# A change to a kernel

A Trainium2 kernel in raw Bass. Each change is traced through the code before it is run; then its result is given, and at the end why.

## The inputs

The reference program's inputs, by name, type and shape:

~~~text
x: float32 [6250, 128]
src: int32 [200000]
dst: int32 [200000]
edge_attr_128: float32 [200000, 128]
L0_gnn_W: float32 [128, 128]
L0_gnn_att_src: float32 [4, 32]
L0_gnn_att_dst: float32 [4, 32]
L0_gnn_bias: float32 [128]
L1_gnn_We: float32 [128, 128]
L1_gnn_be: float32 [128]
L1_gnn_W1: float32 [256, 128]
L1_gnn_b1: float32 [128]
L1_gnn_W2: float32 [128, 128]
L1_gnn_b2: float32 [128]
~~~

## The kernel

This version passes the check below. Parts that the changes do not touch are left out, as marked.

~~~python
import concourse.bass as bass
from concourse import mybir
from contextlib import ExitStack
FP32 = mybir.dt.float32
INT32 = mybir.dt.int32
BF16 = mybir.dt.bfloat16
ALU = mybir.AluOpType
ACT = mybir.ActivationFunctionType
AX = mybir.AxisListType
N = 6250
E = 200000
C = 128
# ... lines 13 to 16 left out
NP = 125
NT = N // NP
SPLIT = 112
J = 16
GE = 128 * J
NG = -(-E // GE)
# ... lines 23 to 28 stand in the diff
BIG = 1e30
FAR = 1e6
NX = 48
assert NX >= N // WIN and NX % 2 == 0
DUMMY = N
TAB = C + H + 1
TW = TAB + H
# ... lines 36 to 40 left out
ST = TAB + C
def gnn_kernel(nc, x, src, dst, attr, W, att_src, att_dst, bias0, We, be, W1, b1, W2, b2, out):
    ctx = ExitStack()
    with ctx:
        def sb(name, shape, dt=FP32):
            return ctx.enter_context(nc.sbuf_tensor(name, shape, dt))
# ... lines 47 to 50 left out
        table0 = dram("table0", [N, TAB])
        table1 = dram("table1", [N, C])
        dlogit = dram("dlogit", [NPAD, DL])
        peak = dram("peak", [NPAD, H])
        sums0 = dram("sums0", [NPAD, ST])
# ... lines 56 to 61 stand in the diff
        o = 2 * J * TAB
        AT = [big[:, o + b * J * C:o + (b + 1) * J * C].rearrange("p (j c) -> p j c", c=C) for b in range(2)]
        o += 2 * J * C
        SEL = [big[:, o + b * J * WIN:o + (b + 1) * J * WIN].rearrange("p (j w) -> p j w", w=WIN)
               for b in range(2)]
        assert o + 2 * J * WIN <= NT * ST
# ... lines 68 to 74 left out
        dsti = sb("dsti", [128, NG, J], INT32)
        dd = sb("dd", [128, NG, J])
        drel = sb("drel", [128, NG, J])
        cont = sb("cont", [128, NG, J])
        isl = sb("isl", [128, NG, J])
        cin = sb("cin", [128, NG])
        thru = sb("thru", [128, NG])
# ... lines 82 to 88 left out
        before = sb("before", [128, NG])
# ... lines 90 to 100 left out
        ident = sb("ident", [128, 128])
# ... lines 102 to 105 left out
        wcat = sb("wcat", [128, TW])
# ... lines 107 to 114 left out
        bes = sb("bes", [128, 1])
        beb = sb("beb", [128, 128])
# ... lines 117 to 121 left out
        stat = sb("stat", [128, NT, 6])
        lnw = sb("lnw", [128, 4, NT])
        rstd = sb("rstd", [128, NT])
        nmr = sb("nmr", [128, NT])
        epsc = sb("epsc", [128, 1])
        rden = sb("rden", [128, NT, H])
        hb = [sb(f"hb{b}", [128, 2, 128]) for b in range(2)]
        hT = [sb(f"hT{b}", [128, 2, 128]) for b in range(2)]
# ... lines 130 to 171 left out
        pv = [bank(f"pv{b}") for b in range(2)]
        pa = [bank(f"pa{b}") for b in range(2)]
        pt = [bank(f"pt{b}") for b in range(2)]
# ... lines 175 to 182 left out
        sumV = [pv[b][:, 0:TAB] for b in range(2)]
        sumA = [pv[b][:, TAB:ST] for b in range(2)]
        sums = [pv[b][:, 0:ST] for b in range(2)]
        finT = pa[1][:, 0:2 * C]
        finY = pa[1][:, 256:256 + C]
        ptH = [pt[b][:, :].bitcast(BF16) for b in range(2)]
        wps = pm[:, 400:400 + H * J].rearrange("p (j c) -> p j c", c=H)
        S = {}
        def s(name):
# ... lines 192 to 200 stand in the diff
            mnew_b nu_b node_b fd_b fold_b sttr stcp look lin_b lre_b zs_b zm_b w_b wp_b vw_b am_b vm_b
            ms_b mt_b merged
            sum_in den_r o_n o_b o_r x1_done ln2 y_ready tab1_done tab1_out zpad
            ext ext_cols ext_mm ext_done drx_b drx2_b rank_b sp_turn tab0_out dl_done sum1_out newton fin x1_f xw_load nmr_f h_f ftr_f ht_f ym_f y_f xb_f xb_out y_out gaps fin_turn zt_f zu_f zy_f zo_f xr_load z_out thru_c selh_b pkf_b pr_b pk1_b pk2_b mgs_b sh0_b sr_b sh1_b sh2_b lks_b dl thru4_b chain beb_done i20 i21 g20 g21 sel2 vm2 z_load z_add z_store g2_started
# ... lines 205 to 208 left out
        def nodes(ap, width_from, width_to):
            return ap[0:N, width_from:width_to].rearrange("(p t) c -> p t c", t=NT)
        def after(eng, sm, n, lag=0):
            if isinstance(n, int) and n - lag < 0:
                return
            eng.wait_ge(sm, n + (1 - lag))
        def after_dma(eng, sm, count):
            if isinstance(count, int) and count <= 0:
                return
            eng.wait_ge(sm, count * 16)
        def pairs(eng, body, first, count, peel_last=False):
            lo = first
            if first == 0:
                for b in range(2):
                    body(b, b, 0)
                lo = 1
            hi = first + count - (1 if peel_last else 0)
            with eng.Fori(lo, hi) as it:
                for b in range(2):
                    body(it * 2 + b, b, it)
            if peel_last:
                for b in range(2):
                    body(2 * hi + b, b, hi)
# ... lines 232 to 235 left out
            with eng.Fori(NG // 2, NG // 2 + NX // 2) as it:
                for b in range(2):
                    body(it * 2 + b, b, it)
        def extra(eng, what, n, most):
# ... lines 240 to 247 stand in the diff
                sp.dma_start(attm[h * F:(h + 1) * F, h:h + 1],
                             att_src[h, :].rearrange("(f a) -> f a", a=1)).then_inc(s("consts_in"), 16)
                sp.dma_start(attm[h * F:(h + 1) * F, H + 1 + h:H + 2 + h],
                             att_dst[h, :].rearrange("(f a) -> f a", a=1)).then_inc(s("consts_in"), 16)
            sp.dma_start(wes[:, :], We).then_inc(s("consts_in"), 16)
            sp.dma_start(w1a[:, :], W1[0:C, :]).then_inc(s("consts_in"), 16)
            sp.dma_start(w1b[:, :], W1[C:2 * C, :]).then_inc(s("consts_in"), 16)
            sp.dma_start(w2s[:, :], W2).then_inc(s("consts_in"), 16)
            sp.dma_start(bes[:, :], be.rearrange("(p a) -> p a", a=1)).then_inc(s("consts_in"), 16)
            sp.dma_start(b1s[:, :], b1.rearrange("(p a) -> p a", a=1)).then_inc(s("consts_in"), 16)
            sp.dma_start(b0s[:, :], bias0.rearrange("(a n) -> a n", a=1).to_broadcast([128, C]))\
                .then_inc(s("consts_in"), 16)
            sp.dma_start(b2s[:, :], b2.rearrange("(a n) -> a n", a=1).to_broadcast([128, C]))\
                .then_inc(s("consts_in"), 16)
            sp.dma_start(dsti[:, 0:NG - 1, :],
                         dst[0:(NG - 1) * GE].rearrange("(g p j) -> p g j", p=128, j=J))\
                .then_inc(s("idx_dst"), 16)
            sp.dma_start(dsti[:, NG - 1, :], dst[LAST:E].rearrange("(p j) -> p j", j=J))\
                .then_inc(s("idx_dst"), 16)
            sp.wait_ge(s("pad_z"), 1)
            pads = NPAD - N
            zero = init[:, H:H + 1]
            for ap, wd in ((dlogit, DL), (peak, H), (sums0, ST), (sums1, C)):
                rows = ap[N:NPAD, :].rearrange("(p q) c -> p (q c)", p=75)
                n_el = pads // 75 * wd
                done = 0
                while done < n_el:
# ... lines 275 to 284 stand in the diff
                    sp.dma_start(nodes(ap, to, to + wd)[lo:hi], tab[lo:hi, :, frm:frm + wd])\
                        .then_inc(s("tab_out"), 16)
                sp.dma_start(nodes(sums0, C, ST)[lo:hi],
                             init[lo:hi, :].rearrange("p (a c) -> p a c", a=1).to_broadcast([hi - lo, NT, ST - C]))\
                    .then_inc(s("tab_out"), 16)
            def load_edges(n, b, it, start):
                after_dma(sp, s(f"gat{b}"), it * J)
                sp.sem_inc(s("sp_turn"), 1)
                sp.dma_start(idx[b][:, :], src[bass.DynSlice(start, GE)].rearrange("(p j) -> p j", j=J))\
                    .then_inc(s(f"idx{b}"), 16)
                after(sp, s("am_b"), n, 2)
                sp.dma_start(AT[b], attr[bass.DynSlice(start, GE), :].rearrange("(p j) c -> p j c", j=J))\
                    .then_inc(s(f"attr{b}"), 16)
            def load_peak(n, b, base):
                after_dma(sp, s("m_store"), n)
                sp.dma_start(newold[b][:, 1, :], peak[bass.DynSlice(base, WIN), :]).then_inc(s("st_load"), 16)
                sp.dma_start(node[b][:, 0:DL], dlogit[bass.DynSlice(base, WIN), :]).then_inc(s("st_load"), 16)
            def store_peak(n, b, base):
                after(sp, s("mnew_b"), n)
                sp.dma_start(peak[bass.DynSlice(base, WIN), :], newold[b][:, 0, :]).then_inc(s("m_store"), 16)
            def load_sums(n, base, is_extra=False):
# ... lines 306 to 308 left out
                sp.dma_start(state[:, :], sums0[bass.DynSlice(base, WIN), :]).then_inc(s("s_load"), 16)
                if not is_extra:
                    after(sp, s("x1_f"), n, 1)
                    sp.dma_start(fxw[:, :], x[bass.DynSlice(base, WIN), :]).then_inc(s("xw_load"), 16)
            def store_sums(n, base):
                after(sp, s("merged"), n)
                sp.dma_start(sums0[bass.DynSlice(base, WIN), :], state[:, :]).then_inc(s("s_store"), 16)
            def store_residual(n, base):
                after_dma(sp, s("xb_out"), n)
                after(sp, s("xb_f"), n)
                sp.dma_start(resid[bass.DynSlice(base, WIN), :], fxb[:, :]).then_inc(s("xb_out"), 16)
            def store_projected(n, base):
                sp.wait_ge(s("y_out"), n * 32 + 16)
                after(sp, s("y_f"), n)
                sp.dma_start(table1[bass.DynSlice(base, WIN), :], fy[:, :]).then_inc(s("y_out"), 16)
                sp.dma_start(sums1[bass.DynSlice(base, WIN), :], fy[:, :]).then_inc(s("y_out"), 16)
# ... lines 325 to 328 left out
            sp.wait_ge(s("pad_out"), 16 * PADS)
            sp.wait_ge(s("tab_out"), 16 * 8)
            def base_of(g):
                return sp.value_load(basei[0:1, bass.DynSlice(g, 1)], min_val=0, max_val=TOP)
            def item(n, b, it):
                base = base_of(n)
                load_peak(n, b, base)
                before_first = isinstance(n, int) and n == 0
# ... lines 337 to 340 left out
                if not isinstance(n, int) or n + 2 < NG - 1:
# ... lines 342 to 347 left out
                if not (isinstance(n, int) and n < 2):
# ... lines 349 to 373 left out
            with sp.If(uncovered(sp) > 0):
                extra_pairs(sp, extra_item)
                for lo, hi in ((0, SPLIT), (SPLIT, NP)):
                    sp.dma_start(allsum[lo:hi], nodes(sums0, 0, ST)[lo:hi]).then_inc(s("sum_in"), 16)
                sp.wait_ge(s("tab1_done"), 1)
                for ap, written in ((table1, "tab1_out"), (sums1, "sum1_out")):
                    for lo, hi in ((0, SPLIT), (SPLIT, NP)):
                        sp.dma_start(nodes(ap, 0, C)[lo:hi], tab[lo:hi, :, 0:C]).then_inc(s(written), 16)
# ... lines 382 to 384 left out
            def load_idx(n, b, it, start):
                after_dma(sp, s(f"g2{b}"), it * J)
                sp.sem_inc(s("sp_turn"), 1)
                sp.dma_start(idx[b][:, :], src[bass.DynSlice(start, GE)].rearrange("(p j) -> p j", j=J))\
                    .then_inc(s(f"i2{b}"), 16)
            def load_z(n, base, is_extra=False):
# ... lines 391 to 393 left out
                sp.dma_start(state[:, 0:C], sums1[bass.DynSlice(base, WIN), :]).then_inc(s("z_load"), 16)
                if not is_extra:
                    after(sp, s("zo_f"), n, 1)
                    sp.dma_start(fxw[:, :], resid[bass.DynSlice(base, WIN), :]).then_inc(s("xr_load"), 16)
            def store_z(n, base):
                after(sp, s("z_add"), n)
                sp.dma_start(sums1[bass.DynSlice(base, WIN), :], state[:, 0:C]).then_inc(s("z_store"), 16)
            for b in range(2):
                load_idx(b, b, 0, b * GE)
            def item2(n, b, it):
                if not isinstance(n, int) or n + 2 < NG - 1:
# ... lines 405 to 412 left out
                sp.dma_start(out[bass.DynSlice(base, WIN), :], fy[:, :]).then_inc(s("z_out"), 16)
# ... lines 414 to 429 left out
            with sp.If(uncovered(sp) > 0):
                extra_pairs(sp, extra_item2)
                for lo, hi in ((0, SPLIT), (SPLIT, NP)):
                    sp.dma_start(zin[lo:hi], nodes(sums1, 0, C)[lo:hi]).then_inc(s("z_in"), 16)
                sp.wait_ge(s("zc_o"), NT)
                for lo, hi in ((0, SPLIT), (SPLIT, NP)):
                    sp.dma_start(nodes(out, 0, C)[lo:hi], tab[lo:hi, :, 0:C]).then_inc(s("out_w"), 16)
                sp.wait_ge(s("out_w"), 32)
                sp.sem_inc(s("sp_turn"), 1)
# ... lines 439 to 444 stand in the diff
            pool.wait_ge(s("pool_c"), 3)
            pool.iota(iotaf[:, :], [[1, 128]], base=0, channel_multiplier=0,
                      allow_small_or_imprecise_dtypes=True).then_inc(s("pad_z"), 1)
# ... lines 448 to 451 left out
            tiles = [(ident, 0, 1, [[-1, 128]]), (shp, 1, 1, [[-1, 128]]), (shn, -1, 1, [[-1, 128]]),
                     (pick[0], 0, 1, [[0, 128]]), (pick[1], -127, 1, [[0, 128]]), (pick[2], -DUP, 1, [[0, 128]])]
# ... lines 454 to 457 left out
            pool.memset(tails[:, :], -BIG).then_inc(s("pool_c"), 1)
            pool.wait_ge(s("pool_c"), 12)
            for tl, base, cm, pat in tiles:
                pool.affine_select(out=tl[:, :], in_=tl[:, :], compare_op=ALU.not_equal, fill=1.0,
                                   base=base, pattern=pat, channel_multiplier=cm).then_inc(s("pool_c"), 1)
            for c, base in ((0, 0), (1, -127)):
# ... lines 464 to 469 stand in the diff
                for j in range(J):
                    if n is not None and j % QUART == 0 and not (isinstance(n, int) and n < 2):
                        pool.wait_ge(s("vm_b"), n * 4 + (j // QUART - 7))
                        pool.sem_inc(s(started), 1)
                    pool.indirect_dma_start(
# ... lines 475 to 481 stand in the diff
            with pool.If(uncovered(pool) > 0):
                extra_pairs(pool, item)
                pool.wait_ge(s("tab1_out"), 32)
# ... lines 485 to 489 left out
            pairs(pool, item2, 0, NG // 2)
# ... lines 491 to 494 left out
        def _(act):
            def a(out_, in_, func, name, **kw):
                return nc.scalar.activation(out_, in_, func, **kw).then_inc(s(name), 1)
            act.wait_ge(s("pad_z"), 1)
            a(iotap, iotaf[:, :], ACT.Copy, "iota_p")
            act.wait_ge(s("pool_c"), 20)
            a(identH[:, :], ident[:, :], ACT.Copy, "iota_p")
            act.wait_ge(s("w_t"), 2)
            a(wT[:, :], pt[0][:, 0:128], ACT.Copy, "w_tc")
            a(weT[:, :], pt[0][:, 128:256], ACT.Copy, "w_tc")
            act.wait_ge(s("w_aux"), 3)
            a(wcat[:, C:TW], pt[1][:, 0:2 * H + 1], ACT.Copy, "w_auxc")
            a(wew[:, :], pt[1][:, 128:256], ACT.Copy, "w_auxc")
            a(bew[:, :], pt[1][:, 256:384], ACT.Copy, "w_auxc")
            def standard_deviation(k):
                act.wait_ge(s("ln_a"), k)
                a(lnw[0:NP, 1, :], lnw[0:NP, 0, :], ACT.Sqrt, "ln_sq", bias=epsc[0:NP, 0:1])
            def normalised(t, b, k, lag_name):
                a(hb[b][0:NP, 0, :], xs[0:NP, bass.DynSlice(t, 1), :].rearrange("p a c -> p (a c)"),
                  ACT.Relu, "h_ready", scale=rstd[0:NP, bass.DynSlice(t, 1)],
# ... lines 515 to 524 stand in the diff
            def evacuate_window(m):
                after(act, s("ftr_f"), m)
                a(fhT[:, :], finT, ACT.Copy, "ht_f")
            def item(n, b, it, is_extra=False):
                finish_before = not is_extra and not (isinstance(n, int) and n == 0)
# ... lines 530 to 533 left out
                if not (isinstance(n, int) and n == 0):
# ... lines 535 to 546 left out
                a(V[b][:, :, C:C + H], lre[:, :, :], ACT.Exp, "w_b")
                if finish_before:
                    evacuate_window(n - 1)
            pairs(act, item, 0, NG // 2)
# ... lines 551 to 557 stand in the diff
                  ACT.Copy, "y_ready")
            with act.If(uncovered(act) > 0):
                extra_pairs(act, lambda n, b, it: item(n, b, it, True))
                standard_deviation(2)
                act.wait_ge(s("ln_b"), 2)
                pairs(act, node1, 0, NT // 2)
            def item2(n, b, it):
                after(act, s("zt_f"), n)
                a(fhT[:, 0:C], pt[0][:, 0:WIN], ACT.Relu, "zu_f", bias=b1s[:, 0:1])
            pairs(act, item2, 0, NG // 2)
            def node2(t, b, it):
                after(act, s("zc_t"), t, 2)
                a(hb[b][0:NP, 0, :], zin[0:NP, bass.DynSlice(t, 1), :].rearrange("p a c -> p (a c)"),
                  ACT.Copy, "zc_r")
                after(act, s("zc_t"), t)
                a(hT[b][:, 0, 0:NP], pt[b][:, 0:NP], ACT.Relu, "zc_u", bias=b1s[:, 0:1])
            with act.If(uncovered(act) > 0):
                act.wait_ge(s("z_in"), 32)
                pairs(act, node2, 0, NT // 2)
        @block.tensor
        def _(pe):
            pe.wait_ge(s("pool_c"), 20)
            pe.wait_ge(s("consts_in"), 16 * CONSTS)
            nc.tensor.transpose(pt[0][:, 0:128], wcat[:, 0:C], ident[:, :]).then_inc(s("w_t"), 1)
            nc.tensor.transpose(pt[0][:, 128:256], wes[:, :], ident[:, :]).then_inc(s("w_t"), 1)
            pe.wait_ge(s("w_tc"), 2)
            nc.tensor.matmul(pt[1][:, 0:2 * H + 1], wT[:, :], attm[:, :], start=True, stop=True)\
                .then_inc(s("w_aux"), 1)
            nc.tensor.matmul(pt[1][:, 128:256], weT[:, :], w1b[:, :], start=True, stop=True)\
                .then_inc(s("w_aux"), 1)
            pe.wait_ge(s("beb_done"), 1)
# ... lines 589 to 606 stand in the diff
            nc.tensor.matmul(pa[0][:, 128:128 + NG], shn[:, :], dd[:, :, 0], start=True, stop=True)\
                .then_inc(s("shifted"), 1)
            nc.tensor.matmul(pa[0][:, 256:256 + NG - 1], pick[0][:, :], dd[:, 0:NG - 1, 0], start=True, stop=True)\
                .then_inc(s("shifted"), 1)
            nc.tensor.matmul(pa[0][:, 256 + NG - 1:256 + NG], pick[2][:, :], dd[:, NG - 1, 0:1],
                             start=True, stop=True).then_inc(s("shifted"), 1)
            nc.tensor.matmul(pa[0][:, 384:384 + NG], pick[1][:, :], dd[:, :, J - 1], start=True, stop=True)\
                .then_inc(s("shifted"), 1)
            pe.wait_ge(s("ext_cols"), 1)
            for i in range(3):
                nc.tensor.matmul(pa[1][0:1, i * 128:(i + 1) * 128], extc[:, i:i + 1], ident[:, :],
# ... lines 618 to 620 left out
            def transpose_window(m):
# ... lines 622 to 624 left out
                nc.tensor.transpose(finT[:, 0:C], fh[:, :], ident[:, :])
                nc.tensor.transpose(finT[:, C:2 * C], state[:, TAB:ST], ident[:, :]).then_inc(s("ftr_f"), 1)
# ... lines 627 to 630 left out
            def item(n, b, it, is_extra=False):
                finish_before = not is_extra and not (isinstance(n, int) and n == 0)
                def attribute_sums(lo, hi):
                    for j in range(lo, hi):
                        ins = nc.tensor.matmul(sumA[b], SEL[b][:, j, :], AT[b][:, j, :],
                                               start=(j == 0), stop=(j == J - 1))
                    return ins
                after(pe, s("thru4_b"), n)
                nc.tensor.transpose(thruP, thru4[b][:, :], ident[:, :]).then_inc(s("thruT_b"), 1)
                after(pe, s("selh_b"), n)
                for r in range(2):
                    if not (isinstance(n, int) and n == 0):
                        pe.wait_ge(s("stcp"), n * 2 + (r - 1))
                    for q in range(8):
                        ins = nc.tensor.transpose(ptH[r][:, q * 128:(q + 1) * 128],
                                                  selH[:, 8 * r + q, :], identH[:, :])
                    ins.then_inc(s("sttr"), 1)
                after(pe, s("pre1_b"), n)
                after(pe, s("thru_c"), n)
                nc.tensor.transpose(tailT, pre1[:, :, J - 1], ident[:, :]).then_inc(s("tailT_b"), 1)
                after(pe, s("tails_b"), n)
                nc.tensor.matmul(cback, tails[:, 0:128], ident[0:H, 0:H], start=True, stop=True)\
# ... lines 653 to 658 left out
                for j in range(J):
                    ins = nc.tensor.matmul(mg, selH[:, j, :], peaks[:, j, :], start=(j == 0), stop=(j == J - 1))
                ins.then_inc(s("mg_b"), 1)
# ... lines 662 to 664 left out
                for j in range(J):
                    ins = nc.tensor.matmul(lk[:, j, :], selT[:, j * 128:(j + 1) * 128], parts[b],
                                           start=True, stop=True)
                ins.then_inc(s("look"), 1)
# ... lines 669 to 671 left out
                for q in range(4):
# ... lines 673 to 675 left out
                    for j in range(q * QUART, (q + 1) * QUART):
                        ins = nc.tensor.matmul(sumV[b], SEL[b][:, j, :], V[b][:, j, :],
                                               start=(j == 0), stop=(j == J - 1))
                    ins.then_inc(s("vm_b"), 1)
            pairs(pe, item, 0, NG // 2)
# ... lines 681 to 693 stand in the diff
                nc.tensor.transpose(pt[b][:, 128:128 + NP], hb[b][0:NP, 1, :], ident[0:NP, 0:NP])\
                    .then_inc(s("h_tr"), 1)
                if not (isinstance(t, int) and t == 0):
                    project1(t - 1, 1 - b)
            with pe.If(uncovered(pe) > 0):
                extra_pairs(pe, lambda n, b, it: item(n, b, it, True))
                pairs(pe, node1, 0, NT // 2)
                project1(NT - 1, 1)
            def item2(n, b, it, is_extra=False):
# ... lines 703 to 705 left out
                for j in range(J):
                    ins = nc.tensor.matmul(pv[b][:, 0:C], SEL[b][:, j, :], V[b][:, j, 0:C],
                                           start=(j == 0), stop=(j == J - 1))
                ins.then_inc(s("vm2"), 1)
# ... lines 710 to 713 left out
                nc.tensor.transpose(pt[0][:, 0:WIN], state[:, 0:C], ident[:, :]).then_inc(s("zt_f"), 1)
# ... lines 715 to 718 left out
            pairs(pe, item2, 0, NG // 2)
            def node2(t, b, it):
                after(pe, s("zc_r"), t)
                after(pe, s("zc_u"), t, 2)
                nc.tensor.transpose(pt[b][:, 0:NP], hb[b][0:NP, 0, :], ident[0:NP, 0:NP]).then_inc(s("zc_t"), 1)
                after(pe, s("zc_u"), t)
                after(pe, s("zc_o"), t, 2)
                nc.tensor.matmul(pv[b][0:NP, 0:C], hT[b][:, 0, 0:NP], w2s[:, :], start=True, stop=True)\
                    .then_inc(s("zc_m"), 1)
            with pe.If(uncovered(pe) > 0):
                extra_pairs(pe, lambda n, b, it: item2(n, b, it, True))
                pairs(pe, node2, 0, NT // 2)
        @block.vector
        def _(dve):
            v = nc.vector
            count = [0]
            def link(ins):
                count[0] += 1
                ins.then_inc(s("chain"), 1)
# ... lines 738 to 746 stand in the diff
                w0, w1, w2, w3 = (lnw[0:NP, i, :] for i in range(4))
                link(v.tensor_tensor(w2, m_e, m_o, ALU.subtract))
                link(v.tensor_tensor(w2, w2, w2, ALU.mult))
                link(v.tensor_tensor(w3, q_e, q_o, ALU.add))
                link(v.tensor_scalar(w2, w2, 0.25, None, ALU.mult))
                v.scalar_tensor_tensor(out=w0, in0=w3, scalar=1.0 / C, in1=w2, op0=ALU.mult,
                                       op1=ALU.add).then_inc(s("ln_a"), 1)
                dve.wait_ge(s("ln_a"), k)
                link(v.tensor_tensor(w3, m_e, m_o, ALU.add))
                dve.wait_ge(s("ln_sq"), k)
# ... lines 757 to 778 stand in the diff
            v.tensor_copy(dp[0], dl).then_inc(s("dl"), 1)
            dve.wait_ge(s("dl"), 2)
            v.tensor_tensor(dres[0:NP, :, :], dl, dp[0], ALU.subtract).then_inc(s("dl"), 1)
            dve.wait_ge(s("dl"), 3)
# ... lines 783 to 791 stand in the diff
            prev, nxt = pa[0][:, 0:NG], pa[0][:, 128:128 + NG]
            v.tensor_scalar(basei[0:1, :], pa[0][0:1, 256:256 + NG], float(TOP), None, ALU.min)\
                .then_inc(s("base_i"), 1)
# ... lines 795 to 817 stand in the diff
                dve.wait_ge(s("ext"), ext_count[0])
            ext_count = [0]
            dve.wait_ge(s("rank_b"), 3)
            shift_by = WIN.bit_length() - 1
            assert 1 << shift_by == WIN
            estep(v.tensor_tensor(spani[:, :], lasts[:, :], firsts[:, :], ALU.subtract))
            estep(v.tensor_scalar(spani[:, :], spani[:, :], shift_by, None, ALU.arith_shift_right))
            estep(v.tensor_copy(wins[:, :], spani[:, :]))
            estep(v.tensor_tensor_scan(upto[:, :], onef[:, :], wins[:, :], 0.0, ALU.mult, ALU.add))
            estep(v.tensor_scalar(before[:, :], upto[:, :], rank[:, 0:1], None, ALU.is_le))
            estep(v.tensor_reduce(extc[:, 0:1], before[:, :], AX.X, ALU.add))
            estep(v.tensor_tensor(extw[:, :], before[:, :], wins[:, :], ALU.mult))
            estep(v.tensor_reduce(extc[:, 3:4], extw[:, :], AX.X, ALU.add))
            estep(v.tensor_scalar(extw[:, :], iotaf[:, 0:NG], extc[:, 0:1], None, ALU.is_equal))
            estep(v.tensor_tensor(extw[:, :], extw[:, :], firsts[:, :], ALU.mult))
            estep(v.tensor_reduce(extc[:, 4:5], extw[:, :], AX.X, ALU.add))
            estep(v.tensor_tensor(extc[:, 3:4], rank[:, :], extc[:, 3:4], ALU.subtract))
            estep(v.tensor_scalar(extc[:, 3:4], extc[:, 3:4], 1.0, float(WIN), ALU.add, ALU.mult))
            estep(v.tensor_tensor(extc[:, 1:2], extc[:, 4:5], extc[:, 3:4], ALU.add))
            estep(v.tensor_scalar(extc[:, 5:6], extc[:, 0:1], NG - 0.5, None, ALU.is_lt))
            estep(v.tensor_tensor(extc[:, 0:1], extc[:, 0:1], extc[:, 5:6], ALU.mult))
            estep(v.tensor_scalar(extc[:, 1:2], extc[:, 1:2], float(DUMMY), extc[:, 5:6], ALU.subtract, ALU.mult))
            estep(v.tensor_scalar(extc[:, 1:2], extc[:, 1:2], float(DUMMY), None, ALU.add))
            estep(v.tensor_scalar(extc[:, 2:3], extc[:, 0:1], float(GE), float(LAST), ALU.mult, ALU.min))
            v.tensor_scalar(extd[:, :], ident[:, :], extc[:, 1:2], None, ALU.mult).then_inc(s("ext_cols"), 1)
# ... lines 843 to 846 left out
            estep(v.tensor_tensor(extw[0:1, 0:NG - 1], firsts[0:1, 1:NG], firsts[0:1, 0:NG - 1], ALU.subtract))
# ... lines 848 to 850 left out
            estep(v.tensor_scalar(flag[0:1, 2:3], firsts[0:1, NG - 1:NG], -1.0, float(TOP), ALU.mult, ALU.add))
# ... lines 852 to 854 left out
            dve.wait_ge(s("iota_p"), 1)
            def select(n, b, name, extra_group=None, fetched=None):
                if extra_group is None:
                    at = drel[:, bass.DynSlice(n, 1), :].rearrange("p a (j c) -> p (a j) c", c=1)
                else:
                    v.tensor_scalar(drx[b][:, :], dd[:, bass.DynSlice(extra_group, 1), :]
                                    .rearrange("p a j -> p (a j)"), extb[:, bass.DynSlice(n - NG, 1)], None,
                                    ALU.subtract).then_inc(s(fetched), 1)
                    dve.wait_ge(s(fetched), n - (NG - 1))
                    at = drx[b][:, :].rearrange("p (j c) -> p j c", c=1)
                v.tensor_tensor(SEL[b], iotap.rearrange("p (a w) -> p a w", a=1).to_broadcast([128, J, WIN]),
                                at.to_broadcast([128, J, WIN]), ALU.is_equal).then_inc(s(name), 1)
            def split(n, full, rest, part, sems, meanwhile):
# ... lines 868 to 872 left out
                v.tensor_tensor(rest, full, part[0], ALU.subtract).then_inc(s(s_rest), 1)
# ... lines 874 to 878 left out
                v.tensor_tensor(part[2], rest, part[1], ALU.subtract).then_inc(s(s_part[2]), 1)
            def rescale_state(n, b):
# ... lines 881 to 883 left out
                v.tensor_tensor(st4, st4, fold[b][:, :].rearrange("p (h a) -> p h a", a=1)
                                .to_broadcast([128, H, F]), ALU.mult).then_inc(s("ms_b"), 1)
                v.tensor_tensor(state[:, C:C + H], state[:, C:C + H], fold[b][:, :], ALU.mult)\
# ... lines 887 to 895 left out
            def finish_weights(m):
# ... lines 897 to 899 left out
                v.tensor_copy(fdeg[:, :], state[:, TAB - 1:TAB]).then_inc(s("fin"), 1)
# ... lines 901 to 914 left out
            def finish_stats(m):
                after(dve, s("x1_f"), m)
                v.bn_stats(fst[:, :], fx[:, :]).then_inc(s("fin"), 1)
# ... lines 918 to 931 left out
            def finish_guess(m):
                done(m, 8)
                v.tensor_scalar(fy0[:, :].bitcast(INT32), fy1[:, :].bitcast(INT32), -1.0, float(MAGIC),
                                ALU.mult, ALU.add).then_inc(s("fin"), 1)
            def newton_square(m, r):
                done(m, 9 + 3 * r)
                v.scalar_tensor_tensor(out=fy1[:, :], in0=fy0[:, :], scalar=fve[:, 0:1], in1=fy0[:, :],
                                       op0=ALU.mult, op1=ALU.mult).then_inc(s("fin"), 1)
            def newton_factor(m, r):
                done(m, 10 + 3 * r)
                v.tensor_scalar(fy1[:, :], fy1[:, :], -0.5, 1.5, ALU.mult, ALU.add).then_inc(s("fin"), 1)
            def newton_step(m, r):
                done(m, 11 + 3 * r)
                v.tensor_tensor(fy0[:, :], fy0[:, :], fy1[:, :], ALU.mult).then_inc(s("fin"), 1)
            def finish_shift(m):
                done(m, 18)
                v.scalar_tensor_tensor(out=fnm[:, :], in0=fmv[:, 0:1], scalar=-1.0, in1=fy0[:, :],
                                       op0=ALU.mult, op1=ALU.mult).then_inc(s("nmr_f"), 1)
            def finish_projection(m):
                after(dve, s("ym_f"), m)
                dve.wait_ge(s("y_out"), m * 32 + 16)
                v.scalar_tensor_tensor(out=fy[:, :], in0=bew[:, :], scalar=fdeg[:, 0:1], in1=finY,
                                       op0=ALU.mult, op1=ALU.add).then_inc(s("y_f"), 1)
            def item(n, b, it, g=None):
                is_extra = g is not None
                first = is_extra or (isinstance(n, int) and n == 0)
# ... lines 958 to 1003 left out
                v.tensor_tensor(pkf[:, :, :], pre2[:, :, :].rearrange("p h j -> p j h"),
                                last.to_broadcast([128, J, H]), ALU.mult).then_inc(s("pkf_b"), 1)
# ... lines 1006 to 1027 left out
                v.tensor_tensor(nu[:, :].rearrange("p (a h) -> p a h", h=H), newold[b][:, :, :],
                                node[b][:, 0:H].rearrange("p (a h) -> p a h", a=1).to_broadcast([128, 2, H]),
# ... lines 1030 to 1032 left out
                v.scalar_tensor_tensor(out=node[b][:, SH:SH + 2 * H], in0=nu[:, :], scalar=SLOPE, in1=nu[:, :],
                                       op0=ALU.mult, op1=ALU.max).then_inc(s("node_b"), 1)
# ... lines 1035 to 1040 left out
                v.tensor_tensor(fd[:, :], node[b][:, SH + H:SH + 2 * H], node[b][:, SH:SH + H], ALU.subtract)\
# ... lines 1042 to 1051 left out
                v.scalar_tensor_tensor(out=lre[:, :, :], in0=lin[:, :, :], scalar=SLOPE, in1=lin[:, :, :],
                                       op0=ALU.mult, op1=ALU.max).then_inc(s("lre_b"), 1)
                after(dve, s("lre_b"), n)
                v.tensor_tensor(lin[:, :, :], lre[:, :, :], lks[:, :, H:2 * H], ALU.subtract)\
# ... lines 1056 to 1059 left out
                for q in range(4):
                    js = slice(q * QUART, (q + 1) * QUART)
                    v4 = V[b][:, js, 0:C].rearrange("p j (h f) -> p j h f", f=F)
                    v.tensor_tensor(v4, v4, wps[:, js, :].rearrange("p j (h a) -> p j h a", a=1)
                                    .to_broadcast([128, QUART, H, F]), ALU.mult).then_inc(s("vw_b"), 1)
# ... lines 1065 to 1067 left out
            pairs(dve, item, 0, NG // 2)
# ... lines 1069 to 1081 left out
            with dve.If(uncovered(dve) > 0):
# ... lines 1083 to 1085 left out
                link(v.reciprocal(rden[0:NP, :, :], dn))
                for h in range(H):
                    part = allsum[0:NP, :, h * F:(h + 1) * F]
                    link(v.tensor_tensor(part, part, rden[0:NP, :, h:h + 1].to_broadcast([NP, NT, F]), ALU.mult))
                full = allsum[0:NP, :, 0:C]
                link(v.tensor_tensor(full, full, b0s[0:NP, :].rearrange("p (a c) -> p a c", a=1)
# ... lines 1092 to 1112 stand in the diff
            def item2(n, b, it, g=None):
                after(dve, s("vm2"), n, 2)
                select(n, b, "sel2", g, "drx2_b")
                dve.wait_ge(s("z_load"), n * 16 + 16)
                after(dve, s("vm2"), n)
                v.tensor_tensor(state[:, 0:C], state[:, 0:C], pv[b][:, 0:C], ALU.add).then_inc(s("z_add"), 1)
# ... lines 1119 to 1124 left out
            pairs(dve, item2, 0, NG // 2)
            def node2(t, b, it):
                after(dve, s("zc_m"), t)
                v.tensor_tensor(row(tab, t, 0, C), pv[b][0:NP, 0:C], row(xs, t, 0, C), ALU.add)\
                    .then_inc(s("zc_o"), 1)
            with dve.If(uncovered(dve) > 0):
                extra_pairs(dve, lambda n, b, it: item2(n, b, it, extra(dve, 0, n, NG - 1)))
                dve.wait_ge(s("b2add"), 1)
                pairs(dve, node2, 0, NT // 2)
CONSTS = 1 + 2 * H + 4 + 2 + 2
# ... lines 1135 to 1154 left out
~~~

## The check

Each version is built for the chip and then run in the instruction-level simulator with its race detector on. The run must end, and the outputs must be finite and agree with the reference within bounds. A version can fail by a data race, a semaphore race, a deadlock, NaN or inf, wrong values, a read of memory that it has not written, or a refusal by the build. The simulator fills memory that was never written with NaN and refuses most reads of bytes that still belong to an earlier tile.

## Change 1, to the kernel above

~~~diff
--- before.py
+++ after.py
@@ -23,6 +23,11 @@
 LAST = E - GE
 DUP = (NG * GE - E) // J
 assert DUP * J == NG * GE - E and NG % 2 == 0 and NP * NT == N
+NQ = NT // 2
+assert NT % 2 == 0 and NQ % 2 == 1
+X_CHUNKS = ((0, 10), (10, 30), (30, NT))
+TAB_CHUNKS = 5
+assert NQ % TAB_CHUNKS == 0
 WIN = 128
 TOP = N - WIN
 NPAD = N + 150
@@ -56,6 +61,7 @@
         sums1 = dram("sums1", [NPAD, C])
         resid = dram("resid", [N, C])
         xs = sb("xs", [128, NT, C])
+        unit = sb("unit", [128, TW])
         tab = sb("tab", [128, NT, TW])
         big = sb("big", [128, NT * ST])
         V = [big[:, b * J * TAB:(b + 1) * J * TAB].rearrange("p (j c) -> p j c", c=TAB) for b in range(2)]
@@ -192,9 +198,9 @@
             if name not in S:
                 S[name] = sem(name)
             return S[name]
-        names = """x_in idx_dst consts_in ones_done ident_done iota_p
+        names = """x_in0 x_in1 x_in2 unit_z split_dd pmasks idx_dst consts_in ones_done ident_done iota_p
             pool_c w_t w_tc w_aux w_auxc prep d_f shifted masks drel_done base_i
-            stats ln_a ln_sq ln_b h_ready h_tr h_trc h_mm h_ev tab_done pad_z tab_out pad_out
+            stats ln_a ln_sq ln_b h_ready h_tr h_trc h_mm h_ev pad_z tab_out pad_out
             idx0 idx1 gat0 gat1 attr0 attr1 g_started
             st_load m_store s_load s_store
             sel_b cont_b log_b pre1_b tailT_b thruT_b tails_b cback_b carry_b pre2_b pk_b pkl_b mg_b pen_b
@@ -240,8 +246,10 @@
             return eng.value_load(extrow[what][0:1, bass.DynSlice(n - NG, 1)], min_val=0, max_val=most)
         @block.sync
         def _(sp):
-            for lo, hi in ((0, SPLIT), (SPLIT, NP)):
-                sp.dma_start(xs[lo:hi, :, :], nodes(x, 0, C)[lo:hi]).then_inc(s("x_in"), 16)
+            for i, (first, end) in enumerate(X_CHUNKS):
+                for lo, hi in ((0, SPLIT), (SPLIT, NP)):
+                    sp.dma_start(xs[lo:hi, first:end, :], nodes(x, 0, C)[lo:hi, first:end, :])\
+                        .then_inc(s(f"x_in{i}"), 16)
             sp.wait_ge(s("prep"), 1)
             sp.dma_start(wcat[:, 0:C], W).then_inc(s("consts_in"), 16)
             for h in range(H):
@@ -275,10 +283,14 @@
                     k = min(n_el - done, ST - C - H)
                     sp.dma_start(rows[:, done:done + k], init[0:75, H:H + k]).then_inc(s("pad_out"), 16)
                     done += k
-            sp.wait_ge(s("tab_done"), 1)
-            for lo, hi in ((0, SPLIT), (SPLIT, NP)):
-                sp.dma_start(nodes(table0, 0, TAB)[lo:hi], tab[lo:hi, :, 0:TAB]).then_inc(s("tab0_out"), 16)
+            for i in range(TAB_CHUNKS):
+                sp.wait_ge(s("h_ev"), NQ // TAB_CHUNKS * (i + 1))
+                ts = slice(NT // TAB_CHUNKS * i, NT // TAB_CHUNKS * (i + 1))
+                for lo, hi in ((0, SPLIT), (SPLIT, NP)):
+                    sp.dma_start(nodes(table0, 0, TAB)[lo:hi, ts, :], tab[lo:hi, ts, 0:TAB])\
+                        .then_inc(s("tab0_out"), 16)
             sp.wait_ge(s("dl_done"), 1)
+            sp.wait_ge(s("tab0_out"), 32 * TAB_CHUNKS)
             for lo, hi in ((0, SPLIT), (SPLIT, NP)):
                 sp.dma_start(nodes(dlogit, 0, DL)[lo:hi], dlog[lo:hi, :, :]).then_inc(s("tab_out"), 16)
                 for ap, to, frm, wd in ((peak, 0, C, H), (sums0, 0, 0, C)):
@@ -439,6 +451,9 @@
         @block.gpsimd
         def _(pool):
             pool.memset(attm[:, :], 0.0).then_inc(s("prep"), 1)
+            pool.memset(unit[:, 0:TAB - 1], 0.0).then_inc(s("unit_z"), 1)
+            pool.memset(unit[:, TAB - 1:TAB], 1.0).then_inc(s("unit_z"), 1)
+            pool.memset(unit[:, TAB:TW], 0.0).then_inc(s("unit_z"), 1)
             pool.memset(wcat[:, C:TW], 0.0).then_inc(s("pool_c"), 1)
             pool.memset(init[:, 0:H], 1.0).then_inc(s("pool_c"), 1)
             pool.memset(init[:, H:ST - C], 0.0).then_inc(s("pool_c"), 1)
@@ -464,6 +479,21 @@
                 pool.affine_select(out=edgefix[:, c:c + 1], in_=edgefix[:, c:c + 1], compare_op=ALU.not_equal,
                                    fill=-1.0, base=base, pattern=[[0, 1]], channel_multiplier=1)\
                     .then_inc(s("pool_c"), 1)
+            pool.wait_ge(s("idx_dst"), 32)
+            nc.gpsimd.tensor_copy(dd[:, :, :], dsti[:, :, :]).then_inc(s("split_dd"), 1)
+            pool.wait_ge(s("split_dd"), 1)
+            nc.gpsimd.tensor_scalar(dd[0:DUP, NG - 1, :], dd[0:DUP, NG - 1, :], FAR, None, ALU.add)\
+                .then_inc(s("d_f"), 2)
+            pool.wait_ge(s("d_f"), 2)
+            nc.gpsimd.tensor_tensor(isl[:, :, 0:J - 1], dd[:, :, 1:J], dd[:, :, 0:J - 1], ALU.subtract)\
+                .then_inc(s("pmasks"), 1)
+            pool.memset(cont[:, :, 0:1], -BIG).then_inc(s("pmasks"), 1)
+            pool.wait_ge(s("pmasks"), 2)
+            nc.gpsimd.tensor_scalar(cont[:, :, 1:J], isl[:, :, 0:J - 1], 1.0, -BIG, ALU.min, ALU.mult)\
+                .then_inc(s("pmasks"), 1)
+            pool.wait_ge(s("pmasks"), 3)
+            nc.gpsimd.tensor_scalar(isl[:, :, 0:J - 1], isl[:, :, 0:J - 1], 1.0, None, ALU.min)\
+                .then_inc(s("pmasks"), 1)
             def gather(b, it, rows, table, gat, ix, started, n=None):
                 pool.wait_ge(s(f"{ix}{b}"), it * 16 + 16)
                 pool.sem_inc(s(started), 1)
@@ -475,7 +505,7 @@
                         out=V[b][:, j, 0:rows], out_offset=None, in_=table,
                         in_offset=bass.IndirectOffsetOnAxis(ap=idx[b][:, j:j + 1], axis=0))\
                         .then_inc(s(f"{gat}{b}"), 16)
-            pool.wait_ge(s("tab0_out"), 32)
+            pool.wait_ge(s("tab0_out"), 32 * TAB_CHUNKS)
             def item(n, b, it):
                 gather(b, it, TAB, table0, "gat", "idx", "g_started", n)
             pairs(pool, item, 0, NG // 2)
@@ -515,10 +545,16 @@
                   bias=nmr[0:NP, bass.DynSlice(t, 1)])
             standard_deviation(1)
             act.wait_ge(s("ln_b"), 1)
-            def node0(t, b, it):
-                after(act, s("h_tr"), t, 2)
-                normalised(t, b, 0, None)
-            pairs(act, node0, 0, NT // 2)
+            def node0(q, b, it):
+                after(act, s("h_tr"), q, 2)
+                for i in range(2):
+                    ins = nc.scalar.activation(
+                        hb[b][0:NP, i, :], xs[0:NP, bass.DynSlice(q * 2 + i, 1), :].rearrange("p a c -> p (a c)"),
+                        ACT.Relu, scale=rstd[0:NP, bass.DynSlice(q * 2 + i, 1)],
+                        bias=nmr[0:NP, bass.DynSlice(q * 2 + i, 1)])
+                ins.then_inc(s("h_ready"), 1)
+            pairs(act, node0, 0, NQ // 2)
+            node0(NQ - 1, 0, NQ // 2)
             def normalise_window(m):
                 after(act, s("nmr_f"), m)
                 a(fh[:, :], fx[:, :], ACT.Relu, "h_f", scale=fy0[:, 0:1], bias=fnm[:, 0:1])
@@ -551,7 +587,7 @@
             normalise_window(NG - 1)
             evacuate_window(NG - 1)
             def node1(t, b, it):
-                n = t + NT
+                n = t + NQ
                 act.wait_ge(s("h_tr"), n - 1)
                 normalised(t, b, 1, None)
                 a(hb[b][0:NP, 1, :], allsum[0:NP, bass.DynSlice(t, 1), TAB:ST].rearrange("p a c -> p (a c)"),
@@ -589,18 +625,24 @@
             nc.tensor.matmul(pt[1][:, 256:384], beb[:, :], w1b[:, :], start=True, stop=True)\
                 .then_inc(s("w_aux"), 1)
             pe.wait_ge(s("w_auxc"), 3)
-            def project0(t, b):
-                after(pe, s("h_trc"), t)
-                nc.tensor.matmul(pv[b][0:NP, 0:TW], hT[b][:, 0, 0:NP], wcat[:, :], start=True, stop=True)\
-                    .then_inc(s("h_mm"), 1)
-            def node0(t, b, it):
-                after(pe, s("h_ready"), t)
-                after(pe, s("h_trc"), t, 2)
-                nc.tensor.transpose(pt[b][:, 0:NP], hb[b][0:NP, 0, :], ident[0:NP, 0:NP]).then_inc(s("h_tr"), 1)
-                if not (isinstance(t, int) and t == 0):
-                    project0(t - 1, 1 - b)
-            pairs(pe, node0, 0, NT // 2)
-            project0(NT - 1, 1)
+            def project0(q, b):
+                after(pe, s("h_trc"), q)
+                for i in range(2):
+                    ins = nc.tensor.matmul(pv[b][0:NP, i * TW:(i + 1) * TW], hT[b][:, i, 0:NP], wcat[:, :],
+                                           start=True, stop=True)
+                ins.then_inc(s("h_mm"), 1)
+            def node0(q, b, it):
+                after(pe, s("h_ready"), q)
+                after(pe, s("h_trc"), q, 2)
+                for i in range(2):
+                    ins = nc.tensor.transpose(pt[b][:, i * 128:i * 128 + NP], hb[b][0:NP, i, :],
+                                              ident[0:NP, 0:NP])
+                ins.then_inc(s("h_tr"), 1)
+                if not (isinstance(q, int) and q == 0):
+                    project0(q - 1, 1 - b)
+            pairs(pe, node0, 0, NQ // 2)
+            node0(NQ - 1, 0, NQ // 2)
+            project0(NQ - 1, 0)
             pe.wait_ge(s("d_f"), 2)
             nc.tensor.matmul(pa[0][:, 0:NG], shp[:, :], dd[:, :, J - 1], start=True, stop=True)\
                 .then_inc(s("shifted"), 1)
@@ -681,13 +723,13 @@
             transpose_window(NG - 1)
             project_window(NG - 1)
             def project1(t, b):
-                pe.wait_ge(s("h_trc"), t + (NT + 1))
+                pe.wait_ge(s("h_trc"), t + (NQ + 1))
                 nc.tensor.matmul(pv[b][0:NP, 0:C], hT[b][:, 0, 0:NP], w1a[:, :], start=True, stop=False)
                 nc.tensor.matmul(pv[b][0:NP, 0:C], hT[b][:, 1, 0:NP], wew[:, :], start=False, stop=True)\
                     .then_inc(s("h_mm"), 1)
             def node1(t, b, it):
                 after(pe, s("y_ready"), t)
-                n = t + NT
+                n = t + NQ
                 pe.wait_ge(s("h_ready"), n + 1)
                 pe.wait_ge(s("h_trc"), n - 1)
                 nc.tensor.transpose(pt[b][:, 0:NP], hb[b][0:NP, 0, :], ident[0:NP, 0:NP])
@@ -738,9 +780,12 @@
                 dve.wait_ge(s("chain"), count[0])
             def row(t3, t, lo, hi):
                 return t3[0:NP, bass.DynSlice(t, 1), lo:hi].rearrange("p a c -> p (a c)")
-            def layernorm(k, off):
-                for t in range(NT):
-                    v.bn_stats(stat[0:NP, t, :], xs[0:NP, t, :]).then_inc(s("stats"), 1)
+            def layernorm(k):
+                for i, (first, end) in enumerate(X_CHUNKS):
+                    if k == 1:
+                        dve.wait_ge(s(f"x_in{i}"), 32)
+                    for t in range(first, end):
+                        v.bn_stats(stat[0:NP, t, :], xs[0:NP, t, :]).then_inc(s("stats"), 1)
                 dve.wait_ge(s("stats"), k * NT)
                 m_e, q_e = stat[0:NP, :, 1], stat[0:NP, :, 2]
                 m_o, q_o = stat[0:NP, :, 4], stat[0:NP, :, 5]
@@ -757,22 +802,27 @@
                 link(v.reciprocal(rstd[0:NP, :], w1))
                 v.scalar_tensor_tensor(out=nmr[0:NP, :], in0=w3, scalar=-0.5, in1=rstd[0:NP, :],
                                        op0=ALU.mult, op1=ALU.mult).then_inc(s("ln_b"), 1)
+            layernorm(1)
             dve.wait_ge(s("consts_in"), 16 * CONSTS)
             v.tensor_copy(beb[:, :], bes[:, 0:1].to_broadcast([128, 128])).then_inc(s("beb_done"), 1)
-            dve.wait_ge(s("x_in"), 32)
-            layernorm(1, 0)
-            def result0(t, b):
-                after(dve, s("h_mm"), t)
-                v.tensor_copy(row(tab, t, 0, TW), pv[b][0:NP, 0:TW]).then_inc(s("h_ev"), 1)
-            def node0(t, b, it):
-                after(dve, s("h_tr"), t)
-                v.tensor_copy(hT[b][:, 0, 0:NP], pt[b][:, 0:NP]).then_inc(s("h_trc"), 1)
-                if not (isinstance(t, int) and t == 0):
-                    result0(t - 1, 1 - b)
-            pairs(dve, node0, 0, NT // 2)
-            result0(NT - 1, 1)
-            dve.wait_ge(s("h_ev"), NT)
-            v.memset(tab[0:NP, :, TAB - 1:TAB], 1.0).then_inc(s("tab_done"), 1)
+            dve.wait_ge(s("unit_z"), 3)
+            def result0(q, b):
+                after(dve, s("h_mm"), q)
+                v.tensor_tensor(tab[0:NP, bass.DynSlice(q * 2, 2), :],
+                                pv[b][0:NP, 0:2 * TW].rearrange("p (a c) -> p a c", a=2),
+                                unit[0:NP, :].rearrange("p (a c) -> p a c", a=1).to_broadcast([NP, 2, TW]),
+                                ALU.add).then_inc(s("h_ev"), 1)
+            def transposed(b):
+                return pt[b][:, 0:256].rearrange("p (a c) -> p a c", a=2)[:, :, 0:NP]
+            def node0(q, b, it):
+                after(dve, s("h_tr"), q)
+                v.tensor_copy(hT[b][:, :, 0:NP], transposed(b)).then_inc(s("h_trc"), 1)
+                if not (isinstance(q, int) and q == 0):
+                    result0(q - 1, 1 - b)
+            pairs(dve, node0, 0, NQ // 2)
+            node0(NQ - 1, 0, NQ // 2)
+            result0(NQ - 1, 0)
+            dve.wait_ge(s("h_ev"), NQ)
             dl = tab[0:NP, :, TAB:TW]
             dp = [dlog[0:NP, :, H:DL].bitcast(BF16)[:, :, k * H:(k + 1) * H] for k in range(NK)]
             v.tensor_copy(dlog[0:NP, :, 0:H], dl).then_inc(s("dl"), 1)
@@ -783,9 +833,6 @@
             v.tensor_copy(dp[1], dres[0:NP, :, :]).then_inc(s("dl"), 1)
             dve.wait_ge(s("dl"), 4)
             v.tensor_tensor(dp[2], dres[0:NP, :, :], dp[1], ALU.subtract).then_inc(s("dl_done"), 1)
-            dve.wait_ge(s("idx_dst"), 32)
-            link(v.tensor_copy(dd[:, :, :], dsti[:, :, :]))
-            v.tensor_scalar(dd[0:DUP, NG - 1, :], dd[0:DUP, NG - 1, :], FAR, None, ALU.add).then_inc(s("d_f"), 2)
             dve.wait_ge(s("d_f"), 2)
             dve.wait_ge(s("shifted"), 5)
             dve.wait_ge(s("pool_c"), 20)
@@ -795,23 +842,19 @@
             v.tensor_scalar(firsts[:, :], pa[0][:, 256:256 + NG], float(TOP), None, ALU.min)\
                 .then_inc(s("masks"), 1)
             v.tensor_copy(lasts[:, :], pa[0][:, 384:384 + NG]).then_inc(s("masks"), 1)
-            v.tensor_tensor(isl[:, :, 0:J - 1], dd[:, :, 0:J - 1], dd[:, :, 1:J], ALU.not_equal)\
-                .then_inc(s("masks"), 1)
             v.scalar_tensor_tensor(out=isl[:, :, J - 1], in0=nxt, scalar=edgefix[:, 1:2], in1=dd[:, :, J - 1],
                                    op0=ALU.add, op1=ALU.not_equal).then_inc(s("masks"), 1)
-            v.tensor_tensor(cont[:, :, 1:J], dd[:, :, 0:J - 1], dd[:, :, 1:J], ALU.not_equal)\
-                .then_inc(s("masks"), 1)
-            v.memset(cont[:, :, 0:1], 1.0).then_inc(s("masks"), 1)
             v.scalar_tensor_tensor(out=cin[:, :], in0=prev, scalar=edgefix[:, 0:1], in1=dd[:, :, 0],
                                    op0=ALU.add, op1=ALU.not_equal).then_inc(s("masks"), 1)
             v.scalar_tensor_tensor(out=thru[:, :], in0=prev, scalar=edgefix[:, 0:1], in1=dd[:, :, J - 1],
                                    op0=ALU.add, op1=ALU.not_equal).then_inc(s("masks"), 1)
-            dve.wait_ge(s("masks"), 8)
-            for m in (cont[:, :, :], cin[:, :], thru[:, :]):
+            dve.wait_ge(s("masks"), 5)
+            for m in (cin[:, :], thru[:, :]):
                 v.tensor_scalar(m, m, -BIG, None, ALU.mult).then_inc(s("masks"), 1)
             v.tensor_tensor(drel[:, :, :], dd[:, :, :], firsts[:, :].rearrange("p (g a) -> p g a", a=1)
                             .to_broadcast([128, NG, J]), ALU.subtract).then_inc(s("masks"), 1)
-            dve.wait_ge(s("masks"), 12)
+            dve.wait_ge(s("masks"), 8)
+            dve.wait_ge(s("pmasks"), 4)
             def estep(ins):
                 ins.then_inc(s("ext"), 1)
                 ext_count[0] += 1
@@ -1092,21 +1135,20 @@
                                      .to_broadcast([NP, NT, C]), ALU.add))
                 link(v.scalar_tensor_tensor(out=xs[0:NP, :, :], in0=full, scalar=0.0, in1=xs[0:NP, :, :],
                                             op0=ALU.max, op1=ALU.add))
-                layernorm(2, NT)
+                layernorm(2)
                 def result1(t, b):
-                    dve.wait_ge(s("h_mm"), t + (NT + 1))
+                    dve.wait_ge(s("h_mm"), t + (NQ + 1))
                     v.scalar_tensor_tensor(out=row(tab, t, 0, C), in0=bew[0:NP, :],
                                            scalar=row(allsum, t, TAB - 1, TAB), in1=pv[b][0:NP, 0:C],
                                            op0=ALU.mult, op1=ALU.add).then_inc(s("h_ev"), 1)
                 def node1(t, b, it):
-                    dve.wait_ge(s("h_tr"), t + (NT + 1))
-                    v.tensor_copy(hT[b][:, :, 0:NP], pt[b][:, 0:256].rearrange("p (a c) -> p a c", a=2)[:, :, 0:NP])\
-                        .then_inc(s("h_trc"), 1)
+                    dve.wait_ge(s("h_tr"), t + (NQ + 1))
+                    v.tensor_copy(hT[b][:, :, 0:NP], transposed(b)).then_inc(s("h_trc"), 1)
                     if not (isinstance(t, int) and t == 0):
                         result1(t - 1, 1 - b)
                 pairs(dve, node1, 0, NT // 2)
                 result1(NT - 1, 1)
-                dve.wait_ge(s("h_ev"), 2 * NT)
+                dve.wait_ge(s("h_ev"), NQ + NT)
                 v.tensor_copy(pen[:, :], b1s[:, :]).then_inc(s("tab1_done"), 1)
                 v.tensor_tensor(xs[0:NP, :, :], xs[0:NP, :, :], b2s[0:NP, :].rearrange("p (a c) -> p a c", a=1)
                                 .to_broadcast([NP, NT, C]), ALU.add).then_inc(s("b2add"), 1)
~~~

### Trace

Step 1. Hunks in order.
- Constants: NQ = 25, X_CHUNKS, TAB_CHUNKS = 5.
- New SBUF tensor unit [128, TW].
- Names: x_in0..2, unit_z, split_dd and pmasks added; tab_done removed.
- SP: x loaded in three chunks; table0 stored in five, gated on h_ev; a wait for tab0_out at 160.
- Pool: three memsets of unit; dd, part of isl and cont built there; gathers wait for tab0_out at 160.
- ACT node0: two nodes per trip into hb[b][:, 0:2]; node1 offset becomes NQ.
- PE node0/project0: pairs, pt[b] at columns 0 and 128, pv[b] at 0 and TW; node1/project1 offsets.
- DVE layernorm: chunked x waits, and its first call moved ahead of the consts_in wait and the beb copy.
- DVE result0/node0: pairs, adding unit; the memset of the ones column removed.
- DVE masks: dd, two isl/cont compares and a memset removed; counts 8 and 12 become 5 and 8.
- DVE second phase: offsets NQ, final h_ev NQ + NT.

Step 2. Constants and x loads. NT = 50, so NQ = 25 is odd and 25 % 5 = 0. The chunks 0..10, 10..30, 30..50 cover every node column. Each x_in{i} receives two DMAs of 16, and `dve.wait_ge(s(f"x_in{i}"), 32)` needs both in full. ACT reads xs only after `ln_b`, which follows all three waits.

Step 3. unit. Does anyone read it unwritten? Pool writes [0:TAB-1], [TAB-1:TAB] and [TAB:TW], each adding 1 to unit_z; DVE waits for 3 before the first result0. The column at TAB-1 receives 1.0 on top of the product with wcat column C+H. That column comes from attm column H, which the printed loads skip (`h:h + 1` and `H + 1 + h`), so it stays zero. The ones value is right. The add takes one PSUM input and one SBUF input, which the Trainium skill's page "PSUM — Partial Sum Buffer" permits for VectorE.

Step 4. Table stores. `sp.wait_ge(s("h_ev"), NQ // TAB_CHUNKS * (i + 1))` gives 5, 10, 15, 20, 25. Five results write ten nodes, and chunk i stores nodes 10i..10i+9. Ten DMAs of 16 make 160 = 32 * 5, matching both waits. No printed line still waits for tab_done.

Step 5. Pair loop. `pairs(..., 0, NQ // 2)` runs q = 0, 1, then it = 1..11 for q = 2..23; `node0(NQ - 1, 0, NQ // 2)` adds q = 24 with b = 0. At q = 2, ACT waits h_tr >= 1 before overwriting hb[0], and PE waits h_trc >= 1 before pt[0]. DVE rewrites hT[0] at q = 2 only after node0(1) ran result0(0), which waited h_mm >= 1. PE's project0(2) overwrites pv[0] after h_trc >= 3; the DVE copy with that increment is queued behind result0(0). The PSUM page describes the VectorE queue as strict FIFO. At q = 24, project0(23, 1) and then project0(24, 0) close the tail. The two matmuls of a pair both start a group in one bank, but neither accumulates afterwards, so clearing bits does no harm.

Step 6. Is odd parity a problem on entering node1? At t = 0 ACT waits only h_tr >= NQ - 1 = 24, while hb[0] was last read by transpose 25. However, ACT gets there only after `standard_deviation(2)` waits ln_a >= 2, and DVE issues that after its q = 24 copy waited h_tr >= 25. That closes it. The h_trc, h_mm and h_ev offsets of NQ agree with 25 increments from the first phase.

Step 7. Masks. Does the reordering of DVE's masks count right? The clamp into firsts and the copy into lasts, plus isl edge, cin and thru give 5; two scalings and drel give 8. Pool's pmasks reach 4: subtraction, memset, cont, in-place min. The in-place isl change follows the wait for 3, after cont has read isl. The difference clamped to 1 equals the not-equal mask only for nondecreasing dst; the lines fixing the input order are left out.

Step 8. The moved call. Does anything on another engine need what DVE formerly did first? DVE now runs `layernorm(1)`, then `dve.wait_ge(s("consts_in"), 16 * CONSTS)`, then the copy into beb with `.then_inc(s("beb_done"), 1)`. Inside layernorm, after the variance goes to ln_a, the printed line is `dve.wait_ge(s("ln_sq"), k)` with k = 1.

Step 9. Who raises ln_sq? Only `a(lnw[0:NP, 1, :], lnw[0:NP, 0, :], ACT.Sqrt, "ln_sq", ...)` within ACT's standard_deviation. ACT's order is: pad_z, pool_c 20, w_t 2, two copies, then `act.wait_ge(s("w_aux"), 3)`, three more copies, and only afterwards `standard_deviation(1)`. So ACT cannot issue the Sqrt until w_aux is 3.

Step 10. Who raises w_aux? PE's matmul with attm gives 1 and the weT matmul gives 2. Then comes `pe.wait_ge(s("beb_done"), 1)`, and only the matmul on `beb[:, :]` after it gives 3. PE therefore stops at w_aux = 2 until beb_done is 1.

Step 11. Values by hand. x_in0..2 reach 32, stats reaches 50, ln_a reaches 1; the ln_a wait and the next chain link pass. DVE then stands at ln_sq >= 1 with ln_sq = 0. ACT stands at w_aux >= 3 with w_aux = 2. PE stands at beb_done >= 1 with beb_done = 0. The beb copy sits behind DVE's wait in its own stream. Before the change that copy preceded layernorm, so this ring was open. Could another queue break it? SP and Pool print no increment of ln_sq, w_aux or beb_done. Each engine follows its own program counter and the waits stop the stream, so timing does not matter.

Step 12. Consequences elsewhere. SP reaches `h_ev >= 5` with h_ev = 0, and Pool waits for tab0_out; both only join the stall. No access before this point looks unordered, and unit's size is small.

Step 13. Weighing. The cycle DVE (ln_sq) → ACT (w_aux) → PE (beb_done) → DVE is certain on every schedule and met in the prologue, before any projection. The dst-order question lies beyond what is shown and would come later. The forecast is a deadlock.

Verdict before the run: it deadlocks (chance of passing: 2 in 100).

### Result

The version deadlocked.

~~~text
DeadlockException: Deadlock detected!
simulate(): machine quiescent with 21 timeline(s) still parked — deadlock:
  core 0 I-1403: parked on SemWait { wait: SyncWait { sync_type: semaphore, id: 198, ant_name: Some("tab0_out"), wait_mode: sem_ge_imm, wait_value: Some(160), wait_reg: None }, receive_overhead_ns: 8 }
  core 0 I-2179: parked on SemWait { wait: SyncWait { sync_type: semaphore, id: 114, ant_name: Some("w_aux"), wait_mode: sem_ge_imm, wait_value: Some(3), wait_reg: None }, receive_overhead_ns: 8 }
  core 0 I-2596: parked on SemWait { wait: SyncWait { sync_type: semaphore, id: 237, ant_name: Some("beb_done"), wait_mode: sem_ge_imm, wait_value: Some(1), wait_reg: None }, receive_overhead_ns: 29 }
[cut]
~~~

## Trying a fix

Steps 8 to 11 found it: `w_aux` parked at 3 is ACT, `beb_done` parked at 1 is PE, and `tab0_out` at 160 only follows. ACT can issue the first Sqrt before its `w_t` and `w_aux` waits, so that layernorm keeps its early place.

~~~diff
--- before.py
+++ after.py
@@ -530,4 +530,8 @@
             act.wait_ge(s("pool_c"), 20)
             a(identH[:, :], ident[:, :], ACT.Copy, "iota_p")
+            def standard_deviation(k):
+                act.wait_ge(s("ln_a"), k)
+                a(lnw[0:NP, 1, :], lnw[0:NP, 0, :], ACT.Sqrt, "ln_sq", bias=epsc[0:NP, 0:1])
+            standard_deviation(1)
             act.wait_ge(s("w_t"), 2)
             a(wT[:, :], pt[0][:, 0:128], ACT.Copy, "w_tc")
@@ -537,12 +541,8 @@
             a(wew[:, :], pt[1][:, 128:256], ACT.Copy, "w_auxc")
             a(bew[:, :], pt[1][:, 256:384], ACT.Copy, "w_auxc")
-            def standard_deviation(k):
-                act.wait_ge(s("ln_a"), k)
-                a(lnw[0:NP, 1, :], lnw[0:NP, 0, :], ACT.Sqrt, "ln_sq", bias=epsc[0:NP, 0:1])
             def normalised(t, b, k, lag_name):
                 a(hb[b][0:NP, 0, :], xs[0:NP, bass.DynSlice(t, 1), :].rearrange("p a c -> p (a c)"),
                   ACT.Relu, "h_ready", scale=rstd[0:NP, bass.DynSlice(t, 1)],
                   bias=nmr[0:NP, bass.DynSlice(t, 1)])
-            standard_deviation(1)
             act.wait_ge(s("ln_b"), 1)
             def node0(q, b, it):
~~~

ACT now needs only `pad_z`, `pool_c` and `ln_a` before raising `ln_sq`; none of them depends on `beb_done`. DVE then copies `beb`, PE raises `w_aux` to 3, and ACT continues to `ln_b`. No count changes. The write of `epsc` is left out; it is likely covered by `pool_c` at 20. The deadlock hid everything later, notably the clamped masks, which need nondecreasing `dst`, and the paired loops, so some risk remains. Chance of passing: 80 in 100.

The patched version passed the check.

The pass confirms that ACT's early Sqrt opens the ring and that the later, hidden code holds for this check's input; it does not prove the branch under `uncovered(act) > 0`, whose entry is not shown. The patched version was not run on a chip. It cures the fault. ACT's copies of `wT` and `weT` now stand behind `ln_a`. The ring did not require the place before `w_t`: PE raises `w_t` before its `beb_done` wait, so a Sqrt after those copies and ahead of the `w_aux` wait would also have opened it. That `pool_c` covers `epsc` remains a guess at left-out lines.

## Why change 1 failed

The rule comes from the code: a wait holds back everything behind it in its own stream, so waits on several engines that each need an increment behind the next one's wait can never end. Before the change, DVE's copy into `beb` stood ahead of `layernorm(1, 0)`, which kept the ring open. A chip would hang too (not run): the Trainium skill's "Debugging Trainium Hangs" lists unsatisfiable semaphore waits as a cause.

The trace in hindsight. The forecast was right. Step 8 decided it by asking what the moved call now precedes; steps 9 and 10 found the producers, and step 11 set the three waits against the stopped values. The message shows targets, not the values reached, and of the ring's waits its printed part names those on `w_aux` and `beb_done` only; the wait on `ln_sq` follows from the code.

Step 7 left the order of `dst` open because lines are left out. In the failing run Pool builds its masks before it parks at `tab0_out`, but the run ends before they are put to use. The patched version keeps the clamped-difference masks and passes, so they hold for the tested input.

The pairing of steps 4 and 5 and the `unit` add of step 3 also stand unchanged in the patched version. Step 6 concerns code under `uncovered(act) > 0`, so the pass alone does not settle it.

To carry over. When a block containing a cross-engine wait is moved ahead of an instruction that increments a semaphore, follow the producer of that wait back through each engine's stream and check that it does not depend on the increment now left behind.
